# A change to a kernel

A Trainium2 kernel in raw Bass for eight cores. Each change is traced through the code before it is run; then its result is given, and at the end why.

## The inputs

From the reference program:

~~~python
kernel_name = 'mk_xattn_seq_d2_seqx_r4_d8e294'
~~~

The reference program's inputs, by name, type and shape, before any split over the cores:

~~~text
x: float32 [8, 256, 512]
ctx_2048: float32 [8, 256, 512]
L0_xattn_Wq: float32 [32, 256]
L0_xattn_bq: float32 [32]
L0_xattn_Wk: float32 [32, 256]
L0_xattn_bk: float32 [32]
L0_xattn_Wv: float32 [256, 256]
L0_xattn_bv: float32 [256]
L1_xattn_ln1_w: float32 [512]
L1_xattn_ln1_b: float32 [512]
L1_xattn_ln2_w: float32 [512]
L1_xattn_ln2_b: float32 [512]
L1_xattn_maa_x: float32 [512]
L1_xattn_maa_w1: float32 [512, 160]
L1_xattn_maa_w2: float32 [5, 32, 512]
L1_xattn_maa_stack: float32 [1, 5, 512]
L1_xattn_time_decay: float32 [512]
L1_xattn_td_w1: float32 [512, 64]
L1_xattn_td_w2: float32 [64, 512]
L1_xattn_u: float32 [32, 16, 1]
L1_xattn_Wr: float32 [512, 512]
L1_xattn_Wk: float32 [512, 512]
L1_xattn_Wv: float32 [512, 512]
L1_xattn_Wg: float32 [512, 512]
L1_xattn_Wo: float32 [512, 512]
L1_xattn_gn_w: float32 [512]
L1_xattn_gn_b: float32 [512]
L1_xattn_ffn_maa_k: float32 [512]
L1_xattn_ffn_maa_r: float32 [512]
L1_xattn_Wfk: float32 [512, 512]
L1_xattn_Wfr: float32 [512, 512]
L1_xattn_Wfv: float32 [512, 512]
~~~

## The kernel

This version passes the check below. Parts that the changes do not touch are left out, as marked.

~~~python
from contextlib import ExitStack
import concourse.bass as bass
from concourse import mybir
ALU = mybir.AluOpType
ACT = mybir.ActivationFunctionType
AX_X, AX_XY = mybir.AxisListType.X, mybir.AxisListType.XY
F32 = mybir.dt.float32
NCORES = 8
P = 128
TOK, E = 256, 512
NH = 2
T = TOK // NH
NT = E // P
DQ = 32
H, D = 32, 16
SL = E // P
G = D // SL
DM, DD = 32, 64
NMIX = 5
MIX_K, MIX_W, MIX_V, MIX_R, MIX_G = range(NMIX)
ROW = TOK + 1
# ... lines 22 to 28 stand in the diff
CROWS = GP * SL
NCH = SL * G // GP
NS = 6
# ... lines 32 to 34 left out
VECS = ["ln1_w", "ln1_b", "maa_x", "time_decay", "u", "gn_w", "gn_b", "ln2_w", "ln2_b", "ffn_k", "ffn_r"]
# ... lines 36 to 39 left out
CONST_W = MAA0 + NMIX * SL
# ... lines 41 to 49 stand in the diff
FILLS = {"load": 12, "shift": 4, "h": 2}
_INS = ["wqk", "bqk", "ctx", "x", "wv", "consts", "heads", "state", "maa_w1", "maa_w2", "td_w1", "td_w2",
        "Wv", "Wk", "Wr", "Wg", "Wo", "Wfk", "Wfr", "Wfv"]
def xattn_rwkv_kernel(nc, io, out_dram):
    with ExitStack() as ctx:
        def sb(name, *shape):
            return ctx.enter_context(nc.sbuf_tensor(name, list(shape), F32))
        def sem(name):
            return ctx.enter_context(nc.semaphore(name))
        states = sb("states", P, NS, CROWS, T)
# ... lines 60 to 63 left out
        wv = sb("wv", P, NH, TOK)
        consts = sb("consts", P, CONST_W)
        heads = sb("heads", P, HEADS_W)
# ... lines 67 to 74 stand in the diff
        ident = consts[:, IDENT0:IDENT0 + P]
        bv = consts[:, BV0:BV0 + NH]
        vecs = {n: consts[:, VEC0 + i * SL:VEC0 + (i + 1) * SL] for i, n in enumerate(VECS)}
        maa_stack = consts[:, MAA0:MAA0 + NMIX * SL].rearrange("p (f s) -> p f s", s=SL)
# ... lines 79 to 87 left out
        vT = sb("vT", P, NT, TOK)
        exp_T = sb("exp_T", P, NT, E)
        exp_sum = sb("exp_sum", P, E)
        neg_max, row_sum, sum_inv = sb("neg_max", P, NT), sb("row_sum", P, NT), sb("sum_inv", P, NT)
        inv_diag = sb("inv_diag", P, NT, P)
        x_res = sb("x_res", P, NH, E)
        xn = sb("xn", P, NH, E)
# ... lines 95 to 102 stand in the diff
        k_sb, v_sb, gate = (sb(n, P, SL, TOK) for n in ["k_sb", "v_sb", "gate"])
        w_tok1, k_mod = (x[:, :, :].rearrange("p a (c t) -> p (a c) t", t=TOK) for x in (x_in, ctx_in))
# ... lines 105 to 116 stand in the diff
        xn2 = xn
        xc, sx2 = xa, sx
# ... lines 119 to 124 left out
        bank = [ctx.enter_context(nc.psum_tensor(f"bank{i}", [P, 512], F32)) for i in range(8)]
        reduce_bank, head_bank, wo_bank, xcT_bank, fill_bank = bank[3], bank[4], bank[7], bank[6], bank[7]
        decay_bank = (bank[5], bank[1])
        var_of, rstd_of = xcT_bank[:, 0:T], xcT_bank[:, T:2 * T]
# ... lines 129 to 134 left out
        def slots(ps):
            return ps[:, :].rearrange("p (s t) -> p s t", t=T)
        def toks(h):
            return slice(h * T, (h + 1) * T)
# ... lines 139 to 144 left out
        w_qk, ctx_landed, w_bqk, w_v0, w_const, w_heads, w_state, w_mix = (sem(n) for n in [
# ... lines 146 to 148 left out
        spread_ready = sem("spread_ready")
        vrep_landed = [sem(f"vrep{gp}_landed") for gp in range(G // GP)]
        out_stored = sem("out_stored")
        consts_set = sem("consts_set")
# ... lines 153 to 156 left out
        attnT_ready = [sem(f"attnT{n}_ready") for n in range(NT)]
# ... lines 158 to 167 stand in the diff
        tw_ready, rate_ready, decay_ready, first_decay_ready = sem("tw_ready"), sem("rate_ready"), sem("decay_ready"), sem("first_decay_ready")
        w_ready, pair_decay_ready, pair_decay0_ready = sem("w_ready"), sem("pair_decay_ready"), sem("pair_decay0_ready")
        k_ready, v_ready, k_second_ready = sem("k_ready"), sem("v_ready"), sem("k_second_ready")
        k_first0_ready, k_first_ready = sem("k_first0_ready"), sem("k_first_ready")
        gate_ready, gate_w_ready = sem("gate_ready"), sem("gate_w_ready")
        pool_kv_ready, added, pool_added = sem("pool_kv_ready"), sem("added"), sem("pool_added")
        kv_ready, row0_ready, scanned, prod_ready, reduced = (sem(n) for n in [
            "kv_ready", "row0_ready", "scanned", "prod_ready", "reduced"])
        bonus_ready, bonus_filled, bonus_v_ready = sem("bonus_ready"), sem("bonus_filled"), sem("bonus_v_ready")
        uk_ready = sem("uk_ready")
# ... lines 178 to 184 stand in the diff
        shift_diff_ready, shift_filled, sx2_first_ready = sem("shift_diff_ready"), sem("shift_filled"), sem("sx2_first_ready")
# ... lines 186 to 188 left out
        fk1_filled = sem("fk1_filled")
# ... lines 190 to 196 stand in the diff
        KEYS_READY = (2, 3)
        def drained(h, use):
# ... lines 199 to 204 left out
            if use == "m2":
                return (xm_ready[MIX_V], 1) if h > 0 else (slot_mixed, SL)
            if use == "td2" and h == 0:
# ... lines 208 to 215 stand in the diff
            return bank[FRONT_BANKS[h, use]]
        def filled(h, use):
            return AT[h, use] + 1
# ... lines 219 to 225 stand in the diff
            s, gp = divmod(c, G // GP)
            v_rows = vrep[:, gp * GP:(gp + 1) * GP, :, toks(h)].rearrange("p g s t -> p (g s) t")
            k_row = k_mod[:, s, toks(h)].unsqueeze(1).to_broadcast([P, CROWS, T])
            return products_of(h, c)[:, :, :], v_rows, k_row
# ... lines 230 to 234 left out
        def _(sp):
            def load(dst, src, s):
                sp.dma_start(dst, src).then_inc(s, 16)
# ... lines 238 to 243 left out
            load(consts[:], io["consts"], w_const)
            load(w_proj["Wv"][:], io["Wv"], w_landed["Wv"])
# ... lines 246 to 252 stand in the diff
                load(w_proj[n][:], io[n], w_landed[n])
            load(heads[:], io["heads"], w_heads)
# ... lines 255 to 260 left out
            for g in range(G):
                for to in range(G):
                    sp.dma_start(vrep[H * to:H * (to + 1), g, :, toks(1)], v_sb[H * g:H * (g + 1), :, toks(1)]).then_inc(vrep_landed[g // GP], 16)
            for h in range(NH):
                for c, cols in enumerate(FV_COLS):
                    sp.wait_ge(out_ready, h * len(FV_COLS) + c + 1)
# ... lines 267 to 273 stand in the diff
            def fill(n, idle=fill_bank):
# ... lines 275 to 321 left out
            def claim(h, use):
                ps = FRONT_BANKS[h, use]
                before = [u for u in FRONT[:AT[h, use]] if FRONT_BANKS[u] == ps]
                if before:
                    pe.wait_ge(*drained(*before[-1]))
                return bank[ps]
# ... lines 328 to 333 left out
            def front_w1_first():
                pe.wait_ge(w_mix, W_MIX)
                ps = claim(0, "w1")
                for s in range(SL):
# ... lines 338 to 369 stand in the diff
                        if early:
                            last.then_inc(slot_filled, 1)
                        if s == SL - 1:
                            last.then_inc(front_filled, 1)
            def first_values():
                for s in range(SL):
                    pe.wait_ge(values_centred, s + 1)
                    pe.wait_ge(xv_ready, s + 1)
                    for o in range(SL):
# ... lines 379 to 383 left out
                        if s == SL - 1:
                            last.then_inc(front_filled, 1)
            def project(h, use, name, f, outs=range(SL), last_part=True):
# ... lines 387 to 395 stand in the diff
                pe.wait_ge(v_ready, SL)
                ps = claim(0, f"spread{g}")
                for to in range(G):
                    last = mm(ps[H * to:H * (to + 1), :], ident[:, H * g:H * (g + 1)], v_sb[:, :, toks(0)], start=True, stop=True)
                last.then_inc(front_filled, 1)
# ... lines 401 to 414 stand in the diff
                pe.wait_ge(v_ready, SL + 1)
# ... lines 416 to 445 left out
            def back_residual(h):
                if h > 0:
                    pe.wait_ge(xr2_ready, h * SL)
                pe.wait_ge(gate_ready, 1)
                pe.wait_ge(x_mid_ready, h + 1)
# ... lines 451 to 457 stand in the diff
                    pe.wait_ge(normed, SL + s + 1 if h > 0 else SL)
                    last = mm(wo_bank[:, :], yw[:, s, toks(h)], w_tok["Wo"][:, s, :], start=False, stop=(s == SL - 1))
# ... lines 460 to 524 left out
            mix(0, MIX_V, MIX_W, MIX_K, MIX_R)
# ... lines 526 to 542 stand in the diff
            mix(1, MIX_W, MIX_R)
            project(1, "k", "Wk", MIX_K)
# ... lines 545 to 556 stand in the diff
            project(1, "g", "Wg", MIX_G, range(0, 1), last_part=False)
# ... lines 558 to 582 left out
        def _(dve):
# ... lines 584 to 634 left out
            def front_ln(h):
# ... lines 636 to 638 left out
                v.bn_aggr(ln_mv[:, h, :], ln_stat[:, h, :]).then_inc(mv_ready, 1)
                if h == 0:
                    return
# ... lines 642 to 650 stand in the diff
                dve.wait_ge(w_const, 16)
                dve.wait_ge(xa_prev_ready, 1)
                for s in range(SL):
                    now = xa[:, s, h * T + 1:(h + 1) * T + 1]
                    dve.wait_ge(xa_ready, s + 1)
                    v.tensor_tensor(sx[:, s, toks(h)], xa[:, s, h * T:(h + 1) * T], now, ALU.subtract).then_inc(sx_ready, 1)
                    dve.wait_ge(sx_ready, s + 1)
# ... lines 658 to 673 stand in the diff
                    if s in VALUE_SLOT_BANK:
# ... lines 675 to 682 left out
            def first_decay():
                dve.wait_ge(w_ready, 1)
                v.tensor_tensor(pair_decay[:, 0, 0, 1:T1], firsts(w_tok1[:, 0:1, toks(0)])[:, 0, :], seconds(w_tok1[:, 0:1, toks(0)])[:, 0, :], ALU.mult).then_inc(pair_decay0_ready, 1)
                dve.wait_ge(xm_ready[MIX_R], 1)
                dve.wait_ge(pair_decay0_ready, 1)
                v.tensor_copy(decay_rows(0), pair_decay[:, 0, 0, :].unsqueeze(1).to_broadcast([P, SROWS, T1])).then_inc(first_decay_ready, 1)
# ... lines 689 to 706 left out
            def wkv_receptance(h):
# ... lines 708 to 711 left out
                v.tensor_tensor(seconds(ps), seconds(ps), firsts(w_tok1[:, :, toks(h)]), ALU.mult).then_inc(r_mod_ready, 1)
            def wkv_bonus_v(h):
# ... lines 714 to 731 stand in the diff
                dve.wait_ge(row0_ready, 1 + h * (c // 2 + 1))
                if h * NCH + c < DVE_KV:
# ... lines 734 to 744 left out
            def wkv_prod(h, c, n=1):
# ... lines 746 to 748 left out
                r_row = slots(front_bank(h, "r"))[:, s, :].rearrange("p (m e) -> p m e", e=2).unsqueeze(1).to_broadcast([P, n * CROWS, HT, 2])
                freed = h * NCH + c + n - 1 - NS
                if freed >= 0:
                    dve.wait_ge(reduced, freed // (G // GP) + 1)
                st = pairs[:, c:c + n, :, 0:HT].rearrange("p b r m -> p (b r) m").unsqueeze(3).to_broadcast([P, n * CROWS, HT, 2])
# ... lines 754 to 776 stand in the diff
                        scale.then_inc(normed, 1)
                        continue
# ... lines 779 to 784 stand in the diff
# ... lines 785 to 810 left out
            def back_out(h):
                dve.wait_ge(th_ffn_ready, h + 1)
                for c, cols in enumerate(FV_COLS):
# ... lines 814 to 817 left out
                    v.scalar_tensor_tensor(x_res[:, h, cols], th_ffn[:, h, cols], 0.5, x_res[:, h, cols], ALU.mult, ALU.add).then_inc(out_ready, 1)
            v.memset(ones[:, :], 1.0).then_inc(consts_set, 1)
# ... lines 820 to 825 stand in the diff
# ... lines 826 to 831 left out
# ... lines 832 to 846 stand in the diff
            mix(1, MIX_K)
# ... lines 848 to 860 stand in the diff
            decay_of_pairs(1)
# ... lines 862 to 875 stand in the diff
# ... lines 876 to 894 left out
        def _(act):
# ... lines 896 to 918 left out
            def first_std():
                act.wait_ge(mv_ready, 1)
                a(ln_var[:, 0:1], ln_mv[:, 0, 1:2], ACT.Sqrt, bias=eps_col[:, 0:1]).then_inc(first_std_ready, 1)
            def front_xa(h):
                act.wait_ge(front_filled, filled(h, "xnT"))
# ... lines 924 to 941 stand in the diff
                    act.wait_ge(w_ready, 2)
                a(rate[:, s, :], slots(front_bank(h, "td2"))[:, s, :], ACT.Exp, bias=vecs["time_decay"][:, s:s + 1]).then_inc(rate_ready, 1)
# ... lines 944 to 946 left out
            def td_decay(h, s):
                n = h * SL + s
                act.wait_ge(pair_decay_ready, h + 1)
                if n == 1:
                    act.wait_ge(k_second_ready, KEYS_READY[0])
# ... lines 952 to 966 stand in the diff
                    act.wait_ge(front_filled, filled(0, f"v{o}"))
                    a(v_sb[:, o, toks(0)], front_bank(0, f"v{o}")[:, 0:T], ACT.Copy).then_inc(v_ready, 1)
# ... lines 969 to 973 left out
            def front_gate(h):
                act.wait_ge(front_filled, filled(h, "g"))
                a(gate[:, :, toks(h)], slots(front_bank(h, "g")), ACT.Silu).then_inc(gate_ready, 1)
            def gate_affine(h):
                act.wait_ge(gate_ready, h + 1)
# ... lines 979 to 985 stand in the diff
                act.wait_ge(stat2_ready, h + 1)
                a(x_res[:, h, :], wo_bank[:, :], ACT.Copy).then_inc(x1_ready, 1)
            def back_square(h):
                act.wait_ge(reduced, (h + 1) * SL)
                for q in range(0, SL, PAIR):
# ... lines 991 to 996 stand in the diff
# ... lines 997 to 1022 left out
            def back_kk(h):
# ... lines 1024 to 1029 left out
                for o in range(SL):
                    act.wait_ge(fk1_filled, o + 1)
                    a(kk[h][:, o, :], fk_bank[o][:, 0:T], ACT.Relu).then_inc(relu_ready, 1)
                    act.wait_ge(relu_ready, 1 + o + 1)
# ... lines 1034 to 1040 stand in the diff
            attention_exp(1)
# ... lines 1042 to 1049 left out
            bring_sqrt()
# ... lines 1051 to 1056 stand in the diff
            td_rate(0, 0)
            td_token(0, slice(0, 1))
            keys(0, "k0", slice(0, 1))
            spread(1)
# ... lines 1061 to 1072 stand in the diff
            td_decay(0, 2)
# ... lines 1074 to 1079 left out
                td_rate(1, s)
# ... lines 1081 to 1091 stand in the diff
            back_x1(0)
# ... lines 1093 to 1106 left out
        def _(pool):
            g_ = nc.gpsimd
# ... lines 1109 to 1118 left out
            def row0(c):
                pool.wait_ge(prod_ready, c + 2)
                g_.tensor_copy(pairs[:, c:c + 2, :, 0], pairs[:, c:c + 2, :, HT]).then_inc(row0_ready, 1)
# ... lines 1122 to 1126 left out
            def products(h, c):
                s, gp = divmod(c, G // GP)
                if h == 0 and s == 0:
                    pool.wait_ge(k_first0_ready, 1)
                    pool.wait_ge(k_second_ready, 1)
                else:
                    pool.wait_ge(k_first_ready, h + 1)
                    pool.wait_ge(k_second_ready, KEYS_READY[h])
                if h == 0:
# ... lines 1136 to 1142 stand in the diff
            def add(h, c):
                pool.wait_ge(pool_kv_ready, h * NCH + c + 1 - DVE_KV)
                if h > 0:
                    pool.wait_ge(row0_ready, 1 + c // 2 + 1)
                g_.tensor_tensor(*add_operands(h, c), ALU.add).then_inc(pool_added, 1)
# ... lines 1148 to 1150 left out
            def first_token():
# ... lines 1152 to 1157 left out
                for i, x in enumerate([xk2, xr2]):
                    g_.tensor_tensor(x[:, :, 0], ffn_first[:, 1 + i, :], xc[:, :, 1], ALU.add).then_inc(first_added, 1)
            def receptance_add():
# ... lines 1161 to 1171 stand in the diff
                g_.tensor_scalar(exp_n[:, n, :], exp_n[:, n, :], sum_inv[:, n:n + 1], 1.0, ALU.mult, ALU.mult).then_inc(attn_ready, 1)
# ... lines 1173 to 1177 left out
            pool.wait_ge(v0_filled, NT)
# ... lines 1179 to 1201 stand in the diff
def kernel(**inputs):
    import numpy as np
# ... lines 1204 to 1206 left out
    def t(name):
        return np.asarray(inputs[name])
    def channels(w, axis):
        shape = w.shape
        w = w.reshape(shape[:axis] + (H, G, SL) + shape[axis + 1:]).swapaxes(axis, axis + 1)
        return w.reshape(shape[:axis] + (P, SL) + shape[axis + 1:])
# ... lines 1213 to 1216 left out
    pre0, pre1 = "L0_xattn_", "L1_xattn_"
# ... lines 1218 to 1221 left out
    arrays = {
        "wqk": np.concatenate([by_partition(t(pre0 + "Wq").T), by_partition(t(pre0 + "Wk").T)], axis=2),
        "bqk": np.concatenate([np.stack([t(pre0 + "bq"), t(pre0 + "bk")], axis=1)] * (P // DQ), axis=0),
        "wv": by_partition(t(pre0 + "Wv").T),
# ... lines 1226 to 1232 stand in the diff
    for n in ["Wo", "Wfr", "Wfv"]:
        arrays[n] = channels(t(pre1 + n).T, 0)
# ... lines 1235 to 1239 left out
    for core in range(NCORES):
        c = context[core]
        states = c[2:2 + D].reshape(H, G, SL * D).swapaxes(0, 1).reshape(P, SL * D)
# ... lines 1243 to 1245 left out
    io = {n: nc.dram_tensor(f"in_{n}", given[0][f"in_{n}"].shape, _mybir.dt.from_np(given[0][f"in_{n}"].dtype), kind="ExternalInput").ap() for n in _INS}
# ... lines 1247 to 1250 left out
~~~

## The check

Each version is built for the chip and then run in the instruction-level simulator with its race detector on. The run must end, and the outputs must be finite and agree with the reference within bounds. A version can fail by a data race, a semaphore race, a deadlock, NaN or inf, wrong values, a read of memory that it has not written, or a refusal by the build. The simulator fills memory that was never written with NaN and refuses most reads of bytes that still belong to an earlier tile.

## Change 1, to the kernel above

~~~diff
--- before.py
+++ after.py
@@ -22,7 +22,7 @@
 HROW = T + 1
 HT = T // 2
 T1 = HT + 1
-DVE_KV = 2
+DVE_KV = 1
 SROWS = 4
 PAIR = 2
 GP = 2
@@ -41,9 +41,9 @@
 HEADS_W = H + 2 * P
 STATE_W = SL * D + 2 * SL
 FRONT_BANKS = {(0, "xnT"): 0, (0, "w1"): 1, (0, "m2"): 2, (0, "m1"): 6, (0, "m0"): 0, (0, "m3"): 5, (0, "v0"): 1, (0, "v1"): 3, (0, "v2"): 4, (0, "v3"): 7,
-               (0, "td1"): 2, (0, "spread0"): 1, (0, "td2"): 2, (0, "k0"): 6, (0, "spread1"): 3, (0, "td2s"): 2, (1, "xnT"): 0, (0, "spread2"): 4, (0, "spread3"): 6,
-               (0, "k"): 1, (0, "w1b"): 6, (1, "w1"): 0, (0, "m4"): 6, (1, "m2"): 2, (1, "m0"): 0, (0, "r"): 7, (1, "v"): 4,
-               (1, "m1"): 2, (1, "m3"): 0, (1, "k"): 3, (1, "td1"): 2, (1, "td2"): 0, (0, "g"): 6, (1, "r"): 2, (1, "m4"): 0, (1, "g"): 0, (0, "fk"): 0}
+               (0, "td1"): 2, (0, "spread0"): 1, (0, "td2"): 2, (0, "k0"): 6, (0, "spread1"): 3, (0, "td2s"): 2, (0, "m4"): 7, (1, "xnT"): 0, (0, "spread2"): 4,
+               (0, "spread3"): 6, (0, "k"): 1, (1, "w1"): 0, (1, "m2"): 2, (1, "m0"): 0, (0, "r"): 7, (1, "v"): 4,
+               (1, "m1"): 2, (1, "m3"): 0, (1, "k"): 3, (1, "td1"): 2, (1, "td2"): 0, (1, "m4"): 6, (0, "g"): 0, (1, "r"): 2, (1, "g"): 0, (0, "fk"): 0}
 FRONT = list(FRONT_BANKS)
 VALUE_SLOT_BANK = {0: 4, 1: 7}
 AT = {use: i for i, use in enumerate(FRONT)}
@@ -67,8 +67,8 @@
         state_in = sb("state_in", P, STATE_W)
         maa_w1 = sb("maa_w1", P, SL, NMIX * DM)
         maa_w2a = sb("maa_w2a", P, SL, P)
-        low_rank = sb("low_rank", DD + DM, SL, P)
-        td_w2, maa_w2b = low_rank[0:DD], low_rank[DD:DD + DM]
+        low_rank = sb("low_rank", DD + DM + 1, SL, P)
+        td_w2, maa_w2b = low_rank[0:DD], low_rank[DD:DD + DM + 1]
         td_w1 = sb("td_w1", P, SL, DD)
         w_proj = {n: sb(n, P, SL, SL, P) for n in ["Wr", "Wk", "Wv", "Wg", "Wfk"]}
         w_tok = {n: sb(n, P, SL, E) for n in ["Wo", "Wfr", "Wfv"]}
@@ -95,8 +95,8 @@
         ln_stat, ln_mv, ln_var, ln_rstd = sb("ln_stat", P, NH, 6), sb("ln_mv", P, NH, 2), sb("ln_var", P, NH), sb("ln_rstd", P, NH)
         xa, sx = sb("xa", P, SL, ROW), sb("sx", P, SL, TOK)
         h_a = sb("h_a", P, TOK)
-        low_act = sb("low_act", DD + DM, TOK)
-        tw, h_b = low_act[0:DD], low_act[DD:DD + DM]
+        low_act = sb("low_act", DD + DM + 1, TOK)
+        tw, h_b = low_act[0:DD], low_act[DD:DD + DM + 1]
         xm = [sb(f"xm{f}", P, SL, T) for f in range(NMIX)]
         xx = xm[MIX_G]
         rate = inv_diag
@@ -105,12 +105,12 @@
         pair_decay = sb("pair_decay", P, NH, SL, T1)
         bonus, bonus_v2 = exp_T[:, 0:2, :].rearrange("p a n -> p (a n)")[:, 0:SL * (T + HT)].rearrange("p (s t) -> p s t", t=T + HT), exp_sum[:, 0:SL * HT].rearrange("p (s t) -> p s t", t=HT)
         xx1 = exp_sum[:, :].rearrange("p (s t) -> p s t", t=T)
-        products_now = sb("products_now", P, CROWS, T)
+        products_now = [sb("products_now", P, CROWS, T)[:, :, :], vT[:, :, :].rearrange("p m (a t) -> p (m a) t", t=T)]
         vrep = sb("vrep", P, G, SL, TOK)
         exp_n = vrep[:, 0:2, :, :].rearrange("p g s t -> p (g s t)").rearrange("p (n m) -> p n m", m=E)
         gate_b = gate
         bonus_v = exp_T[:, 2:4, :].rearrange("p a (c t) -> p (a c) t", t=TOK)
-        sq, rstd = vT, wv[:, 0, :]
+        sq, rstd = xn[:, :, :].rearrange("p a (c t) -> p (a c) t", t=TOK), wv[:, 0, :]
         gate_w, yw = th_ffn[:, :, :].rearrange("p a (c t) -> p (a c) t", t=TOK), bonus_v
         ln2_stat, ln2_mv, ln2_var, ln2_rstd = sb("ln2_stat", P, NH, 6), sb("ln2_mv", P, NH, 2), sb("ln2_var", P, NH), sb("ln2_rstd", P, NH)
         ln2_neg_mean, ln2_shift = sb("ln2_neg_mean", P, 1), sb("ln2_shift", P, 1)
@@ -158,10 +158,10 @@
         attn_filled, x_mid_ready = sem("attn_filled"), sem("x_mid_ready")
         front_filled = sem("front_filled")
         stat_ready, mv_ready, lvar_ready, lrstd_ready, xn_ready = (sem(n) for n in ["stat_ready", "mv_ready", "lvar_ready", "lrstd_ready", "xn_ready"])
-        first_std_ready = sem("first_std_ready")
+        first_std_ready, neg_mean_ready, mean_scaled = sem("first_std_ready"), sem("neg_mean_ready"), sem("mean_scaled")
         xa_prev_ready = sem("xa_prev_ready")
-        xa_ready, sx_ready, sx1_ready, sx1_scaled, xx1_ready = (sem(n) for n in ["xa_ready", "sx_ready", "sx1_ready", "sx1_scaled", "xx1_ready"])
-        xx_ready, ha_ready, hb_ready = sem("xx_ready"), sem("ha_ready"), [sem(f"hb{h}_ready") for h in range(NH)]
+        xa_ready, sx_ready, sx1_ready, xx1_ready = (sem(n) for n in ["xa_ready", "sx_ready", "sx1_ready", "xx1_ready"])
+        xx_ready, ha_ready = sem("xx_ready"), sem("ha_ready")
         mixed = [sem(f"mixed{f}") for f in range(NMIX)]
         xm_ready = [sem(f"xm{f}_ready") for f in range(NMIX)]
         slot_filled, slot_mixed, xv_ready = sem("slot_filled"), sem("slot_mixed"), sem("xv_ready")
@@ -178,7 +178,7 @@
         bonus_cross_ready, r_mod_ready = sem("bonus_cross_ready"), sem("r_mod_ready")
         sq_ready, var_filled, gstd_ready, grstd_ready = (sem(n) for n in ["sq_ready", "var_filled", "gstd_ready", "grstd_ready"])
         weighted, normed, gated, wo_filled, x1_ready = (sem(n) for n in ["weighted", "normed", "gated", "wo_filled", "x1_ready"])
-        gate_b_ready, slot_scaled = sem("gate_b_ready"), sem("slot_scaled")
+        gate_b_ready, slot_scaled, affine_ready = sem("gate_b_ready"), sem("slot_scaled"), sem("affine_ready")
         value_summed, value_mean_ready, values_centred, state_summed = sem("value_summed"), sem("value_mean_ready"), sem("values_centred"), sem("state_summed")
         xr2_scaled = sem("xr2_scaled")
         scaled, ffn_vecs_ready, first_scaled, first_added = sem("scaled"), sem("ffn_vecs_ready"), sem("first_scaled"), sem("first_added")
@@ -190,7 +190,7 @@
         xcT_filled, xc_ready, sx2_ready, xk2_ready, xr2_ready = (sem(n) for n in ["xcT_filled", "xc_ready", "sx2_ready", "xk2_ready", "xr2_ready"])
         relu_ready, kk_ready, fr_filled, th_ffn_ready, fv_filled, gated_ffn, out_ready = (sem(n) for n in [
             "relu_ready", "kk_ready", "fr_filled", "th_ffn_ready", "fv_filled", "gated_ffn", "out_ready"])
-        DRAINED = {"xnT": (xa_ready, SL), "w1": (ha_ready, 1), "w1b": (hb_ready[0], 1), "k0": (k_second_ready, 1), "r": (prod_ready, NCH),
+        DRAINED = {"xnT": (xa_ready, SL), "w1": (ha_ready, 1), "k0": (k_second_ready, 1), "r": (prod_ready, NCH),
                    "td1": (tw_ready, 1), "td2": (rate_ready, SL), "g": (gate_ready, 1), "fk": (relu_ready, 1)}
         DRAINED.update({f"m{f}": (xm_ready[f], 1) for f in range(NMIX)})
         DRAINED.update({f"spread{g}": (spread_ready, g + 1) for g in range(G)})
@@ -208,8 +208,6 @@
                 return rate_ready, 1
             if use == "td2s":
                 return rate_ready, SL
-            if use == "w1" and h > 0:
-                return hb_ready[1], 1
             s, per = DRAINED[use]
             return s, (h + 1) * per
         def front_bank(h, use):
@@ -219,7 +217,8 @@
         def buf(h, c):
             return (h * NCH + c) % NS
         def products_of(h, c):
-            return states[:, c, :, :] if h * NCH + c < DVE_KV else products_now
+            n = h * NCH + c
+            return states[:, c, :, :] if n < DVE_KV else products_now[n % 2]
         def decay_rows(n):
             return decay_bank[n % 2][:, 0:SROWS * T1].rearrange("p (a t) -> p a t", t=T1)
         def kv_operands(h, c):
@@ -246,7 +245,7 @@
             load(state_in[:], io["state"], w_state)
             load(maa_w1[:], io["maa_w1"], w_mix)
             load(maa_w2a[:], io["maa_w2"][0:P, :, :], w_mix)
-            load(maa_w2b, io["maa_w2"][P:P + DM, :, :], w_mix)
+            load(maa_w2b, io["maa_w2"][P:P + DM + 1, :, :], w_mix)
             load(td_w1[:], io["td_w1"], w_mix)
             load(td_w2, io["td_w2"], w_mix)
             for n in ["Wk", "Wr"]:
@@ -267,7 +266,7 @@
                     sp.dma_start(out_dram[toks(h), cols], x_res[:, h, cols]).then_inc(out_stored, 16)
             sp.wait_ge(out_stored, 16 * NH * len(FV_COLS))
         W_MIX = 16 * 5
-        CONSTS_SET = 4
+        CONSTS_SET = 5
         @block.tensor
         def _(pe):
             mm = nc.tensor.matmul
@@ -338,32 +337,19 @@
                     pe.wait_ge(xx_ready, s + 1)
                     last = mm(ps[:, 0:T], maa_w1[:, s, 0:P], xx[:, s, :], start=(s == 0), stop=(s == SL - 1))
                 last.then_inc(front_filled, 1)
-            def front_w1_gate():
-                ps = claim(0, "w1b")
-                for s in range(SL):
-                    last = mm(ps[DD:DD + DM, 0:T], maa_w1[:, s, P:NMIX * DM], xx[:, s, :], start=(s == 0), stop=(s == SL - 1))
-                last.then_inc(front_filled, 1)
             def front_w1(h):
-                pe.wait_ge(w_mix, W_MIX)
                 ps = claim(h, "w1")
-                pe.wait_ge(xx1_ready, 1)
-                for s in range(SL):
-                    mm(ps[:, 0:T], maa_w1[:, s, 0:P], xx1[:, s, :], start=(s == 0), stop=(s == SL - 1))
-                for s in range(SL):
-                    last = mm(ps[DD:DD + DM, T:2 * T], maa_w1[:, s, P:NMIX * DM], xx1[:, s, :], start=(s == 0), stop=(s == SL - 1))
+                for s in range(SL):
+                    pe.wait_ge(xx1_ready, s + 1)
+                    last = mm(ps[:, 0:T], maa_w1[:, s, 0:P], xx1[:, s, :], start=(s == 0), stop=(s == SL - 1))
                 last.then_inc(front_filled, 1)
             def mix(h, *group):
-                if MIX_G in group:
-                    pe.wait_ge(hb_ready[h], 1)
-                else:
-                    pe.wait_ge(ha_ready, h + 1)
-                if h > 0:
-                    pe.wait_ge(hb_ready[1], 1)
+                pe.wait_ge(ha_ready, h + 1)
                 ps = [slots(claim(h, f"m{f}")) for f in group]
                 for s in range(SL):
                     for f, of in zip(group, ps):
                         lo = f * DM % P
-                        w2, hid = (maa_w2a, h_a) if f * DM < P else (maa_w2b, h_b)
+                        w2, hid = maa_w2a, h_a
                         early = (h, f) == (0, MIX_V) and s in VALUE_SLOT_BANK
                         into = bank[VALUE_SLOT_BANK[s]][:, 0:T] if early else of[:, s, :]
                         last = mm(into, w2[lo:lo + DM, s, :], hid[lo:lo + DM, toks(h)], start=True, stop=True)
@@ -387,9 +373,10 @@
                 pe.wait_ge(w_landed[name], 16)
                 pe.wait_ge(xm_ready[f], h + 1 if f != MIX_V else 1)
                 ps = slots(claim(h, use))
+                x = xm[MIX_V] if (h, f) == (1, MIX_G) else xm[f]
                 for o in outs:
                     for s in range(SL):
-                        last = mm(ps[:, o, :], w_proj[name][:, s, o, :], xm[f][:, s, :], start=(s == 0), stop=(s == SL - 1))
+                        last = mm(ps[:, o, :], w_proj[name][:, s, o, :], x[:, s, :], start=(s == 0), stop=(s == SL - 1))
                 if last_part:
                     last.then_inc(front_filled, 1)
             def spread(g):
@@ -401,14 +388,25 @@
             def td_hidden(h):
                 pe.wait_ge(xm_ready[MIX_W], h + 1)
                 ps = claim(h, "td1")
-                for s in range(SL):
-                    last = mm(ps[0:DD, 0:T], td_w1[:, s, :], xm[MIX_W][:, s, :], start=(s == 0), stop=(s == SL - 1))
+                mixing_input = xx if h == 0 else xx1
+                for s in range(SL):
+                    mm(ps[0:DD, 0:T], td_w1[:, s, :], xm[MIX_W][:, s, :], start=(s == 0), stop=(s == SL - 1))
+                    last = mm(ps[DD:DD + DM, 0:T], maa_w1[:, s, P:NMIX * DM], mixing_input[:, s, :], start=(s == 0), stop=(s == SL - 1))
                 last.then_inc(front_filled, 1)
-            def td_out(h, use="td2", slots_of=range(SL)):
+            def first_decay():
+                pe.wait_ge(tw_ready, 1)
+                ps = slots(claim(0, "td2"))
+                mm(ps[:, 0, :], td_w2[:, 0, :], tw[:, toks(0)], start=True, stop=True).then_inc(front_filled, 1)
+            def decay_and_gate(h):
                 pe.wait_ge(tw_ready, h + 1)
-                ps = slots(claim(h, use))
-                for s in slots_of:
-                    last = mm(ps[:, s, :], td_w2[:, s, :], tw[:, toks(h)], start=True, stop=True)
+                use, slots_of = ("td2s", range(1, SL)) if h == 0 else ("td2", range(SL))
+                ps, of_gate = slots(claim(h, use)), slots(claim(h, "m4"))
+                for s in range(SL):
+                    if s in slots_of:
+                        decay = mm(ps[:, s, :], td_w2[:, s, :], tw[:, toks(h)], start=True, stop=True)
+                        if s == SL - 1:
+                            decay.then_inc(front_filled, 1)
+                    last = mm(of_gate[:, s, :], maa_w2b[:, s, :], h_b[:, toks(h)], start=True, stop=True)
                 last.then_inc(front_filled, 1)
             def wkv_bonus(h):
                 pe.wait_ge(w_heads, 16)
@@ -451,7 +449,7 @@
                 mm(wo_bank[:, :], ident, x_res[:, h, :], start=True, stop=False)
             def back_bias(h, slots_of, cols=slice(0, E)):
                 pe.wait_ge(w_landed["Wo"], 16)
-                pe.wait_ge(gate_b_ready, (h + 1) * SL)
+                pe.wait_ge(gate_b_ready, SL)
                 token_sum(wo_bank, gate_b[:, :, toks(h)], w_tok["Wo"], slots_of, False, False, cols)
             def back_wo(h):
                 for s in range(SL):
@@ -526,17 +524,15 @@
             first_values()
             td_hidden(0)
             spread(0)
-            td_out(0, "td2", range(0, 1))
+            first_decay()
             project(0, "k0", "Wk", MIX_K, range(0, 1))
             spread(1)
-            td_out(0, "td2s", range(1, SL))
+            decay_and_gate(0)
             front_xnT(1)
             spread(2)
             spread(3)
             project(0, "k", "Wk", MIX_K, range(1, SL))
-            front_w1_gate()
             front_w1(1)
-            mix(0, MIX_G)
             mix(1, MIX_V, MIX_K)
             project(0, "r", "Wr", MIX_R)
             project(1, "v", "Wv", MIX_V)
@@ -545,12 +541,11 @@
             wkv_bonus(0)
             td_hidden(1)
             wkv_reduce(0, 0)
-            td_out(1)
+            decay_and_gate(1)
             wkv_bonus_out(0)
             project(0, "g", "Wg", MIX_G)
             wkv_reduce(0, 1)
             project(1, "r", "Wr", MIX_R)
-            mix(1, MIX_G)
             wkv_reduce(0, 2)
             wkv_reduce(0, 3)
             back_residual(0)
@@ -642,9 +637,8 @@
                 dve.wait_ge(mv_ready, h + 1)
                 v.tensor_scalar(ln_var[:, h:h + 1], ln_mv[:, h, 1:2], EPS, None, ALU.add).then_inc(lvar_ready, 1)
             def front_ln_apply(h):
-                if h == 0:
-                    dve.wait_ge(first_std_ready, 1)
-                    v.reciprocal(ln_rstd[:, 0:1], ln_var[:, 0:1]).then_inc(lrstd_ready, 1)
+                dve.wait_ge(first_std_ready, 1)
+                v.reciprocal(ln_rstd[:, 0:1], ln_var[:, 0:1]).then_inc(lrstd_ready, 1)
                 dve.wait_ge(lrstd_ready, h + 1)
                 normalise(xn, h, ln_mv[:, h, 0:1], ln_rstd[:, h:h + 1], xn_ready)
             def front_tokens(h):
@@ -658,16 +652,28 @@
                     v.scalar_tensor_tensor(xx[:, s, :], sx[:, s, toks(h)], vecs["maa_x"][:, s:s + 1], now, ALU.mult, ALU.add).then_inc(xx_ready, 1)
             def mix(h, f):
                 if h > 0:
-                    dve.wait_ge(sx1_ready, 1)
+                    dve.wait_ge(sx1_ready, SL)
                 ps = slots(front_bank(h, f"m{f}"))
                 dve.wait_ge(front_filled, filled(h, f"m{f}"))
                 for s in range(SL):
                     v.scalar_tensor_tensor(ps[:, s, :], ps[:, s, :], maa_stack[:, f, s:s + 1], sx[:, s, toks(h)], ALU.add, ALU.mult).then_inc(mixed[f], 1)
                 done = h + 1 if f != MIX_V else 1
                 dve.wait_ge(mixed[f], done * SL)
-                if (h, f) == (1, MIX_G):
-                    dve.wait_ge(front_filled, filled(0, "g"))
                 v.tensor_tensor(xm[f][:, :, :], ps, xa[:, :, h * T + 1:(h + 1) * T + 1], ALU.add).then_inc(xm_ready[f], 1)
+            def mix_gate(h):
+                if h > 0:
+                    dve.wait_ge(sx1_ready, SL)
+                    dve.wait_ge(front_filled, filled(1, "v"))
+                ps = slots(front_bank(h, "m4"))
+                dve.wait_ge(front_filled, filled(h, "m4"))
+                v.tensor_tensor(ps, ps, sx[:, :, toks(h)], ALU.mult).then_inc(mixed[MIX_G], 1)
+                dve.wait_ge(mixed[MIX_G], h + 1)
+                to = xm[MIX_G] if h == 0 else xm[MIX_V]
+                v.tensor_tensor(to[:, :, :], ps, xa[:, :, h * T + 1:(h + 1) * T + 1], ALU.add).then_inc(xm_ready[MIX_G], 1)
+            def second_input():
+                for s in range(SL):
+                    dve.wait_ge(sx1_ready, s + 1)
+                    v.scalar_tensor_tensor(xx1[:, s, :], sx[:, s, toks(1)], vecs["maa_x"][:, s:s + 1], xa[:, s, T + 1:2 * T + 1], ALU.mult, ALU.add).then_inc(xx1_ready, 1)
             def mix_values():
                 x, ps = xm[MIX_V], slots(front_bank(0, "m2"))
                 for s in range(SL):
@@ -714,18 +720,21 @@
                 dve.wait_ge(bonus_filled, h + 1)
                 if h > 0:
                     dve.wait_ge(reduced, SL)
+                dve.wait_ge(front_filled, filled(1, "td1"))
                 c_row = head_bank[:, 0:T].unsqueeze(1).to_broadcast([P, SL, T])
                 v.tensor_tensor(bonus_v[:, :, toks(h)], v_sb[:, :, toks(h)], c_row, ALU.mult).then_inc(bonus_v_ready, 1)
                 c_row = head_bank[:, T:T + HT].unsqueeze(1).to_broadcast([P, SL, HT])
                 v.tensor_tensor(bonus_v2[:, :, :], firsts(v_sb[:, :, toks(h)]), c_row, ALU.mult).then_inc(bonus_v_ready, 1)
-            def wkv_kv(h, c):
-                s, gp = divmod(c, G // GP)
+            def first_products():
                 dve.wait_ge(k_second_ready, 1)
                 dve.wait_ge(k_first0_ready, 1)
-                dve.wait_ge(spread_ready, GP * (gp + 1))
-                v.tensor_tensor(*kv_operands(h, c), ALU.mult).then_inc(kv_ready, 1)
+                k_row = k_mod[:, 0, toks(0)].unsqueeze(1).to_broadcast([P, SL, T])
+                dve.wait_ge(spread_ready, 1)
+                v.tensor_tensor(states[:, 0, 0:SL, :], vrep[:, 0, :, toks(0)], k_row, ALU.mult).then_inc(kv_ready, 1)
+                dve.wait_ge(front_filled, filled(0, "spread1"))
+                v.tensor_tensor(states[:, 0, SL:2 * SL, :], slots(front_bank(0, "spread1")), k_row, ALU.mult).then_inc(kv_ready, 1)
             def wkv_add(h, c):
-                dve.wait_ge(kv_ready, c + 1)
+                dve.wait_ge(kv_ready, GP)
                 v.tensor_tensor(*add_operands(h, c), ALU.add).then_inc(added, 1)
             def wkv_scan(h, c):
                 n = h * SL + c // (G // GP)
@@ -754,23 +763,22 @@
                 out = states[:, buf(h, c):buf(h, c) + n, :, :].rearrange("p b r (m e) -> p (b r) m e", e=2)
                 v.tensor_tensor(out, st, r_row, ALU.mult).then_inc(prod_ready, n)
             def back_weight(h):
-                dve.wait_ge(gate_w_ready, (h + 1) * SL)
+                dve.wait_ge(gate_w_ready, SL)
                 dve.wait_ge(reduced, (h + 1) * SL)
                 dve.wait_ge(sq_ready, (h + 1) * SL)
                 v.tensor_tensor(yw[:, :, toks(h)], slots(reduce_bank), gate_w[:, :, toks(h)], ALU.mult).then_inc(weighted, 1)
             def back_scale(h):
                 dve.wait_ge(gstd_ready, h + 1)
+                if h == 0:
+                    v.reciprocal(rstd[:, toks(0)], rstd[:, toks(0)]).then_inc(grstd_ready, 1)
+                    dve.wait_ge(grstd_ready, 1)
+                    r_row = rstd[:, toks(0)].unsqueeze(1).to_broadcast([P, SL, T])
+                    v.tensor_tensor(yw[:, :, toks(0)], slots(reduce_bank), r_row, ALU.mult).then_inc(scaled, 1)
+                    return
                 v.reciprocal(rstd_of, rstd[:, toks(h)]).then_inc(grstd_ready, 1)
                 dve.wait_ge(grstd_ready, h + 1)
-                dve.wait_ge(weighted, h + 1)
-                if h == 0:
-                    r_row = rstd_of.unsqueeze(1).to_broadcast([P, SL, T])
-                    v.tensor_tensor(slots(reduce_bank), yw[:, :, toks(h)], r_row, ALU.mult).then_inc(scaled, 1)
-                    dve.wait_ge(scaled, 1)
-                    dve.wait_ge(gate_b_ready, SL)
-                    v.tensor_tensor(yw[:, :, toks(h)], slots(reduce_bank), gate_b[:, :, toks(h)], ALU.add).then_inc(normed, SL)
-                    return
-                dve.wait_ge(gate_b_ready, NH * SL)
+                dve.wait_ge(weighted, 1)
+                dve.wait_ge(gate_b_ready, SL)
                 for s in range(SL):
                     scale = v.tensor_tensor(yw[:, s, toks(h)], yw[:, s, toks(h)], rstd_of, ALU.mult)
                     if s == 0:
@@ -779,6 +787,10 @@
                     scale.then_inc(slot_scaled, 1)
                     dve.wait_ge(slot_scaled, s)
                     v.tensor_tensor(yw[:, s, toks(h)], yw[:, s, toks(h)], gate_b[:, s, toks(h)], ALU.add).then_inc(normed, 1)
+            def back_gate():
+                dve.wait_ge(gate_ready, 1)
+                dve.wait_ge(affine_ready, SL)
+                v.tensor_tensor(yw[:, :, toks(0)], slots(reduce_bank), gate[:, :, toks(0)], ALU.mult).then_inc(normed, SL)
             def back_ln(h):
                 dve.wait_ge(wo_filled, h + 1)
                 v.bn_stats(ln2_stat[:, h, :], wo_bank[:, :]).then_inc(stat2_ready, 1)
@@ -820,6 +832,7 @@
             v.memset(eps_col[:, :], EPS).then_inc(consts_set, 1)
             v.memset(half_neg[:, :], -0.5).then_inc(consts_set, 1)
             v.memset(pair_decay[:, :, :, 0:1], 0.0).then_inc(consts_set, 1)
+            v.memset(low_act[DD + DM:DD + DM + 1, :], 1.0).then_inc(consts_set, 1)
             dve.wait_ge(consts_set, CONSTS_SET)
             key_weights()
             attention()
@@ -832,15 +845,14 @@
             mix_values()
             mix(0, MIX_W)
             mix(0, MIX_K)
-            front_ln_apply(1)
             mix(0, MIX_R)
             first_decay()
             first_key()
-            wkv_kv(0, 0)
+            first_products()
             wkv_add(0, 0)
             wkv_scan(0, 0)
-            wkv_kv(0, 1)
-            wkv_add(0, 1)
+            second_input()
+            mix_gate(0)
             decay_of_pairs(0)
             wkv_scan(0, 1)
             mix(1, MIX_V)
@@ -848,13 +860,13 @@
             wkv_bonus(0)
             wkv_receptance(0)
             wkv_scan(0, 2)
-            mix(0, MIX_G)
             wkv_scan(0, 3)
             mix(1, MIX_W)
             wkv_prod(0, 0, 2)
             mix(1, MIX_R)
             wkv_bonus_v(0)
             wkv_prod(0, 2, 2)
+            mix_gate(1)
             wkv_scan(0, 4)
             wkv_scan(0, 5)
             wkv_prod(0, 4, 2)
@@ -862,14 +874,13 @@
             wkv_scan(0, 6)
             wkv_scan(0, 7)
             wkv_prod(0, 6, 2)
-            mix(1, MIX_G)
             wkv_bonus(1)
             wkv_receptance(1)
             wkv_scan(1, 0)
             wkv_scan(1, 1)
-            back_weight(0)
             back_scale(0)
             wkv_prod(1, 0, 2)
+            back_gate()
             wkv_scan(1, 2)
             back_ln(0)
             wkv_scan(1, 3)
@@ -924,18 +935,22 @@
                 ps = slots(front_bank(h, "xnT"))
                 for s in range(SL):
                     a(xa[:, s, h * T + 1:(h + 1) * T + 1], ps[:, s, :], ACT.Identity, bias=vecs["ln1_b"][:, s:s + 1], scale=vecs["ln1_w"][:, s:s + 1]).then_inc(xa_ready, 1)
+            def front_apply():
+                act.wait_ge(mv_ready, NH)
+                a(ln2_neg_mean[:, :], ln_mv[:, 1, 0:1], ACT.Copy, scale=-1.0).then_inc(neg_mean_ready, 1)
+                act.wait_ge(neg_mean_ready, 1)
+                act.wait_ge(lrstd_ready, NH)
+                a(ln2_shift[:, :], ln2_neg_mean[:, :], ACT.Copy, scale=ln_rstd[:, 1:2]).then_inc(mean_scaled, 1)
+                act.wait_ge(mean_scaled, 1)
+                a(xn[:, 1, :].rearrange("p (s g h) -> p h g s", s=SL, g=G), x_res[:, 1, :].rearrange("p (h g s) -> p h g s", s=SL, g=G),
+                  ACT.Identity, bias=ln2_shift[:, 0:1], scale=ln_rstd[:, 1:2]).then_inc(xn_ready, 1)
             def front_h(h):
                 act.wait_ge(front_filled, filled(h, "w1"))
                 ps = front_bank(h, "w1")
                 a(h_a[:, toks(h)], ps[:, 0:T], ACT.Tanh).then_inc(ha_ready, 1)
-                if h > 0:
-                    a(h_b[:, toks(h)], ps[DD:DD + DM, T:2 * T], ACT.Tanh).then_inc(hb_ready[1], 1)
-            def front_h_gate():
-                act.wait_ge(front_filled, filled(0, "w1b"))
-                a(h_b[:, toks(0)], front_bank(0, "w1b")[DD:DD + DM, 0:T], ACT.Tanh).then_inc(hb_ready[0], 1)
             def td_hidden(h):
                 act.wait_ge(front_filled, filled(h, "td1"))
-                a(tw[:, toks(h)], front_bank(h, "td1")[0:DD, 0:T], ACT.Tanh).then_inc(tw_ready, 1)
+                a(low_act[0:DD + DM, toks(h)], front_bank(h, "td1")[0:DD + DM, 0:T], ACT.Tanh).then_inc(tw_ready, 1)
             def td_rate(h, s):
                 act.wait_ge(front_filled, filled(h, "td2s" if h == 0 and s > 0 else "td2"))
                 if h > 0:
@@ -952,15 +967,13 @@
                 if n >= 2:
                     act.wait_ge(scanned, (n - 1) * (G // GP) * GP)
                 a(decay_rows(n), pair_decay[:, h, s, :].unsqueeze(1).to_broadcast([P, SROWS, T1]), ACT.Copy).then_inc(decay_ready, 1)
-            def shift_scale():
-                act.wait_ge(sx1_ready, 1)
-                for s in range(SL):
-                    a(xx1[:, s, :], sx[:, s, toks(1)], ACT.Copy, scale=vecs["maa_x"][:, s:s + 1]).then_inc(sx1_scaled, 1)
             def evacuate(h, use, dst, ready):
                 act.wait_ge(front_filled, filled(h, use))
                 a(dst[:, :, toks(h)], slots(front_bank(h, use)), ACT.Copy).then_inc(ready, 1)
             def spread(g):
                 act.wait_ge(front_filled, filled(0, f"spread{g}"))
+                if g == 1:
+                    act.wait_ge(kv_ready, GP)
                 a(vrep[:, g, :, toks(0)], slots(front_bank(0, f"spread{g}")), ACT.Copy).then_inc(spread_ready, 1)
             def first_values():
                 for o in range(SL):
@@ -979,7 +992,7 @@
                 act.wait_ge(front_filled, filled(1, "w1"))
                 for s in range(SL):
                     a(gate_w[:, s, toks(h)], gate[:, s, toks(h)], ACT.Copy, scale=vecs["gn_w"][:, s:s + 1]).then_inc(gate_w_ready, 1)
-                act.wait_ge(gate_w_ready, (h + 1) * SL)
+                act.wait_ge(gate_w_ready, SL)
                 for s in range(SL):
                     a(gate_b[:, s, toks(h)], gate[:, s, toks(h)], ACT.Copy, scale=vecs["gn_b"][:, s:s + 1]).then_inc(gate_b_ready, 1)
             def back_x1(h):
@@ -991,6 +1004,10 @@
                     a(sq[:, q:q + PAIR, toks(h)], slots(reduce_bank)[:, q:q + PAIR, :], ACT.Square).then_inc(sq_ready, PAIR)
             def bring_sqrt():
                 a(wait_col[:, :], eps_col[:, :], ACT.Sqrt)
+            def back_affine():
+                act.wait_ge(scaled, 1)
+                for s in range(SL):
+                    a(slots(reduce_bank)[:, s, :], yw[:, s, toks(0)], ACT.Identity, bias=vecs["gn_b"][:, s:s + 1], scale=vecs["gn_w"][:, s:s + 1]).then_inc(affine_ready, 1)
             def back_gstd(h):
                 act.wait_ge(var_filled, h + 1)
                 a(rstd[:, toks(h)], var_of, ACT.Sqrt, bias=eps_col[:, 0:1]).then_inc(gstd_ready, 1)
@@ -1034,7 +1051,7 @@
                     a(kk[h][:, o, :], kk[h][:, o, :], ACT.Square).then_inc(kk_ready, 1)
             def back_th(h):
                 act.wait_ge(fr_filled, h + 1)
-                act.wait_ge(weighted, NH)
+                act.wait_ge(weighted, 1)
                 a(th_ffn[:, h, :], fr_bank[h][:, :], ACT.Tanh, scale=0.5).then_inc(th_ffn_ready, 1)
             attention_inputs()
             attention_exp(0)
@@ -1051,6 +1068,7 @@
             first_std()
             front_xa(0)
             front_h(0)
+            front_apply()
             first_values()
             td_hidden(0)
             spread(0)
@@ -1061,12 +1079,10 @@
             front_xa(1)
             spread(2)
             spread(3)
-            shift_scale()
             for s in range(1, SL):
                 td_rate(0, s)
             td_token(0, slice(1, SL))
             keys(0, "k", slice(1, SL))
-            front_h_gate()
             front_h(1)
             td_decay(0, 1)
             bonus_keys(0, slice(0, SL))
@@ -1081,11 +1097,11 @@
             td_token(1, slice(0, SL))
             td_decay(1, 0)
             front_gate(0)
-            gate_affine(0)
             td_decay(1, 1)
             bring_sqrt()
             back_square(0)
             back_gstd(0)
+            back_affine()
             td_decay(1, 2)
             front_gate(1)
             gate_affine(1)
@@ -1136,7 +1152,7 @@
                     pool.wait_ge(spread_ready, GP * (gp + 1))
                 else:
                     pool.wait_ge(vrep_landed[gp], 16 * GP * G)
-                earlier = h * NCH + c - DVE_KV
+                earlier = h * NCH + c - DVE_KV - 1
                 if earlier > 0:
                     pool.wait_ge(pool_added, earlier)
                 g_.tensor_tensor(*kv_operands(h, c), ALU.mult).then_inc(pool_kv_ready, 1)
@@ -1161,11 +1177,9 @@
                 pool.wait_ge(xr2_scaled, SL)
                 g_.tensor_tensor(xr2[:, :, 1:T], xr2[:, :, 1:T], xc[:, :, 2:T + 1], ALU.add).then_inc(xr2_ready, SL)
             def front_shift():
-                pool.wait_ge(xa_ready, NH * SL)
-                g_.tensor_tensor(sx[:, :, toks(1)], xa[:, :, T:2 * T], xa[:, :, T + 1:2 * T + 1], ALU.subtract).then_inc(sx1_ready, 1)
-            def front_input():
-                pool.wait_ge(sx1_scaled, SL)
-                g_.tensor_tensor(xx1[:, :, :], xx1[:, :, :], xa[:, :, T + 1:2 * T + 1], ALU.add).then_inc(xx1_ready, 1)
+                for s in range(SL):
+                    pool.wait_ge(xa_ready, SL + s + 1)
+                    g_.tensor_tensor(sx[:, s, toks(1)], xa[:, s, T:2 * T], xa[:, s, T + 1:2 * T + 1], ALU.subtract).then_inc(sx1_ready, 1)
             pool.wait_ge(consts_set, CONSTS_SET)
             for n in range(NT):
                 pool.wait_ge(sum_inv_ready, n + 1)
@@ -1179,23 +1193,28 @@
             g_.tensor_tensor(shift_diff[:, 1:T], ident[:, 0:T - 1], ident[:, 1:T], ALU.subtract).then_inc(shift_diff_ready, 1)
             ffn_scales()
             front_shift()
-            front_input()
+            products(0, 1)
             keys(0)
-            for c in range(2, NCH):
+            products(0, 2)
+            add(0, 1)
+            for c in range(3, NCH):
                 products(0, c)
-                add(0, c)
+                add(0, c - 1)
             keys(1)
-            for c in range(0, 6):
+            products(1, 0)
+            add(0, NCH - 1)
+            row0(0)
+            for c in range(1, 6):
                 products(1, c)
-                if c % 2 == 0:
-                    row0(c)
-                add(1, c)
+                add(1, c - 1)
+                if c % 2 == 1:
+                    row0(c + 1)
+            add(1, 5)
             ln_power(0, ln2_var, ln2_rstd, lvar2_ready, lrstd2_ready)
             products(1, 6)
-            row0(6)
+            products(1, 7)
             add(1, 6)
             first_token()
-            products(1, 7)
             add(1, 7)
             receptance_add()
             ln_power(1, ln2_var, ln2_rstd, lvar2_ready, lrstd2_ready)
@@ -1226,7 +1245,7 @@
         "consts": np.concatenate([np.eye(P, dtype=np.float32), by_partition(t(pre0 + "bv").reshape(TOK, 1))[:, :, 0]] + [column[n] for n in VECS] + [stack], axis=1),
         "heads": np.concatenate([same_head[:, 0:H], same_head, same_head * np.float32(1.0 / D)], axis=1),
         "maa_w1": channels(t(pre1 + "maa_w1"), 0),
-        "maa_w2": channels(t(pre1 + "maa_w2").reshape(NMIX * DM, E), 1).transpose(0, 2, 1),
+        "maa_w2": channels(np.concatenate([t(pre1 + "maa_w2").reshape(NMIX * DM, E), t(pre1 + "maa_stack").reshape(NMIX, E)[MIX_G:]], axis=0), 1).transpose(0, 2, 1),
         "td_w1": channels(t(pre1 + "td_w1"), 0),
         "td_w2": channels(t(pre1 + "td_w2"), 1).transpose(0, 2, 1),
     }
~~~

### Trace

1. Hunks in order.
- `DVE_KV` 2→1. `FRONT_BANKS`: "w1b" goes, (0,"m4")→7, (1,"m4")→6, (0,"g")→0.
- `low_rank` and `low_act` grow to 97 partitions. `products_now` becomes a pair, the second on `vT`. `sq` moves onto `xn`.
- Semaphores: `neg_mean_ready`, `mean_scaled`, `affine_ready` come; `hb_ready`, `sx1_scaled` go. `CONSTS_SET` is 5.
- PE: the gate hidden product joins `td_hidden`; the gate mix joins `decay_and_gate`.
- DVE: `mix_gate`, `second_input`, `first_products`, `back_gate`; `back_weight(0)` goes.
- ACT: `front_apply`, `back_affine`; `gate_affine(0)`, `shift_scale`, `front_h_gate` go.
- Pool: shift per slot, products one chunk ahead of adds.
- Host: `maa_w2` gains the `maa_stack` row of MIX_G.

2. Do the 97 rows match? `maa_w2` has 160+1 rows and the load takes 128:161, which is 33 rows into `low_rank[64:97]`. Five loads remain, so `W_MIX` = 80 holds. `h_b` is `low_act[64:97]`. ACT writes rows 0:96, and DVE's `memset(low_act[96:97], 1.0)` writes the last row. There are five memsets and `CONSTS_SET = 5`. DVE waits for them, and PE's gate product follows `tw_ready`, which descends from later DVE work. The ones row times the stack row supplies the addition that `mix_gate` omits.

3. Are the products into td1's bank legal? Both use K=128 and write bank 2, partitions 0:64 and 64:96. The Trainium skill's PSUM page makes the zero region bank × quadrant, so the interleaved groups do not clear each other. In `decay_and_gate`, row tiles 0 and 64 write banks 2 and 7 (h=0), then 0 and 6 (h=1). Different row tiles never meet in one bank there. The K=33 operands both start at partition 64.

4. Does `FRONT` order equal PE issue order? td2, k0, spread1, td2s, m4, (1,xnT), spread2, spread3, k, (1,w1), m2, m0, r, v, m1, m3, k, td1, td2, m4, (0,g), (1,r), (1,g) all match the calls. td2s increments on the s=3 decay, m4 on the following matmul. The counts agree.

5. Claims. (0,m4) in bank 7 follows v3. (0,r) follows m4, with `xm_ready[MIX_G]` ≥ 1 from `mix_gate(0)`. (1,m0) follows (1,w1) with `ha_ready` ≥ 2. (1,m4) follows spread3 with `spread_ready` ≥ 4. (0,g) follows (1,td2) with `rate_ready` ≥ 8. (1,g) follows (0,g) with `gate_ready` ≥ 1. Whether a `fill` touches bank 7 between m4 and its drain depends on omitted bodies; no printed call lies there.

6. Does `mix_gate` overwrite live operands? For h=0 it writes `xx`, last read by `td_hidden(0)`, and it waits for the later m4 fill. For h=1 it writes `xm[MIX_V]` and waits for `filled(1, "v")`. `project(1,"g")` reads that buffer after `xm_ready[MIX_G]` ≥ 2. `xx1` shares `exp_sum` with `bonus_v2`; the added wait on `filled(1, "td1")` is after its last reader.

7. `first_products`: could DVE and ACT read bank 3 together? ACT's `spread(1)` waits `kv_ready` ≥ 2, both DVE multiplies. The second has one PSUM operand, which is legal. Its rows 4:8 are g=1, the order of `(g s)`. Is there a cycle? The multiplies need k0, which ACT evacuates before `spread(1)`, plus the PE spread fill, which needs neither. No cycle forms. `wkv_add` waits for 2.

8. Pool buffers. Chunk 1 uses `vT` as 8 rows × 128, chunk 2 the other buffer, chunk 3 `vT` again after `pool_added` ≥ 3-1-1 = 1, which is add(0,1). Middle: chunk n=8 waits 6, covering add 6. Last: n=15 waits 13, covering n=13. `add(1,0)` wants `pool_kv_ready` ≥ 8, met by products n=1..8. `row0(2)` precedes `add(1,2)`, `row0(4)` precedes `add(1,4)`, `row0(6)` precedes `add(1,6)`.

9. Deadlock from moving `add(0,7)` behind `keys(1)` and `products(1,0)`? The second-half keys need ACT and PE work for h=1. `decay_and_gate(1)` follows `wkv_reduce(0,0)`, which needs `wkv_prod(0,0,2)`, placed before `mix_gate(1)` on DVE. `td_decay(1,0)` needs `scanned` ≥ 12, chunks 0..5, whose adds precede `keys(1)`. `row0(6)` needs `prod_ready` 8, and DVE's `wkv_prod(0,6,2)` needs, of Pool's work, nothing beyond the adds through (0,7), issued earlier. None of these closes a loop.

10. `second_input` waits `sx1_ready` s+1, from Pool after `xa_ready` 5..8. ACT's `front_xa(1)` comes after `spread(1)`, already released by `first_products`. PE's (1,xnT) follows `decay_and_gate(0)`, which waits on `tw_ready`, `rate_ready` ≥ 1 and v3's drain, none held by `second_input`.

11. `front_apply`: bias is -mean·rstd, scale rstd, each step waited on. The column order `(s g h)` matches `channels`, though `normalise` is unseen. `front_ln(1)` is not in the printed DVE tail, so it lies before `mix_values`, ahead of anything needing ACT's `first_values`. `lrstd_ready` keeps two producers.

12. Back half, h=0. `back_scale` writes `yw` from bank 3 times rstd. ACT waits `scaled` ≥ 1, then writes bank 3 with gn_w and gn_b. DVE waits `affine_ready` ≥ 4 and multiplies by the raw gate. Algebraically this equals the old form. `normed` still gains 4 after the last use of bank 3. `scaled` comes after scan(1,1), whose decays ACT issued before `back_affine`. Changed waits `weighted` 1, `gate_w_ready` 4 and `gate_b_ready` 4 match the h=1 producers. Omitted waits on these cannot be checked.

13. `sq` on `xn`, which is also `xn2`. Square(0) is read by the variance matmuls before `gstd_ready`, and `xn2` of half 0 depends on that chain. Square(1), however, writes columns in both halves of `xn`, including `xn[:, 0, :]`, which half 0's transpose reads. Safety needs ACT to have waited for PE work that covers PE's reads of that half before `back_square(1)`. Its place in ACT's tail is omitted. `back_x1(0)` is printed before that tail, and the variance of half 1 shares bank 6 with the transpose, which favours the safe order without proving it.

14. Weighing: every printed chain closes, and no certain fault was found. The riskiest new access is `sq` over `xn[:, 0, :]` for h=1, supported by the ACT order after `back_x1(0)` but not closed by a printed line. The reuse of the `vT` product buffer from one chunk to a later one is closed by `pool.wait_ge(pool_added, earlier)`. The forecast is a pass, with a data race on `xn` as the main alternative.

Verdict before the run: it passes the check (chance of passing: 76 in 100).

### Result

The version passed the check.

## Why change 1 passed

A near version failed with a data race:

~~~text
RaceCondition: Single-core race (core 0)
WRITE(exp_sum) without proper synchronization with prior op READ(exp_sum) which is PE instruction #242, but this WRITE is only synchronized with PE instructions through #240.
Prior Instruction I-445 :  PE Matmult out=[dt.float32@bank2_set+32768:[[512, 32], [1, 128]]] in=[dt.float32@exp_sum_set:[[512, 128], [1, 128]], dt.float32@maa_w1_set+128:[[640, 128], [1, 32]]] start_tensor_calc=True stop_tensor_calc=False tile_size=(128, 32) tile_position=(0, 64) 
[cut]
~~~

From that version to this one:

~~~diff
--- before.py
+++ after.py
@@ -721,4 +721,5 @@
                 if h > 0:
                     dve.wait_ge(reduced, SL)
+                dve.wait_ge(front_filled, filled(1, "td1"))
                 c_row = head_bank[:, 0:T].unsqueeze(1).to_broadcast([P, SL, T])
                 v.tensor_tensor(bonus_v[:, :, toks(h)], v_sb[:, :, toks(h)], c_row, ALU.mult).then_inc(bonus_v_ready, 1)
@@ -1051,5 +1052,5 @@
             def back_th(h):
                 act.wait_ge(fr_filled, h + 1)
-                act.wait_ge(weighted, NH)
+                act.wait_ge(weighted, 1)
                 a(th_ffn[:, h, :], fr_bank[h][:, :], ACT.Tanh, scale=0.5).then_inc(th_ffn_ready, 1)
             attention_inputs()
~~~

The change moves the second reader of `xx1` later. Before it, `front_w1(1)` did both products from `xx1`; now the `MIX_G` product, `maa_w1[:, s, P:NMIX * DM]`, sits in `td_hidden(1)`, which PE issues after `wkv_bonus(0)`. `xx1` and `bonus_v2` are both views of `exp_sum`. In `wkv_bonus_v(0)` the wait `bonus_filled` ≥ 1 covers only PE work issued before `td_hidden(1)`, so it says nothing about those reads.

`dve.wait_ge(front_filled, filled(1, "td1"))` closes this. The increment hangs on the s=3 gate matmul, the last reader of `xx1`, and matmuls complete in program order by the Trainium skill's TensorE page.

The near version lacked that line. Its message names a read of `exp_sum` with `maa_w1_set+128`, into bank2, tile (0, 64), start True: the s=0 gate matmul of `td_hidden(1)`, since (1, "td1") is bank 2. The WRITE was ordered only through #240. The cut message does not name the writer; it is likely the `bonus_v2` write, the one before which the wait was added. The old kernel was protected because `front_w1(1)` came well before `wkv_bonus(0)`.

The deciding rule, from the message and code, is that an engine's write needs a wait covering every earlier read of the same bytes by another engine.

The other edit, `weighted` to 1, matches the dropped `back_weight(0)`. With `NH` the wait would likely never be met; not run to that point.

The trace in hindsight. The forecast was right. Step 6 decided it: it paired `xx1` with `bonus_v2` on `exp_sum` and closed the pair with the wait on `filled(1, "td1")`. Recounted and holding: waits of 1, 6 and 13 on `pool_added`, `scanned` ≥ 12, `rate_ready` ≥ 8, and the claim order of the banks. Step 14 ranked `sq` over `xn` as riskiest, though step 6's pair is the one that broke in the near version. Steps 5 (fills on bank 7), 11 (place of `front_ln(1)`), 12 (omitted waits) and 13 (place of `back_square(1)`) rested on left-out lines. The pass settles those doubts for the simulator, not for the chip.

To carry over. When a matmul that reads an aliased buffer is moved later on PE, check each later writer of any view of that buffer for a wait that covers the moved read, not merely the earlier PE work.
